# A change to a kernel

A Trainium2 kernel in raw Bass. Each change is traced through the code before it is run; then its result is given, and at the end why.

## The inputs

The reference program's inputs, by name, type and shape:

~~~text
x: float32 [64, 128, 128]
ctx_1024: float32 [64, 77, 128]
fside_Bx16xSxS2_0: float32 [64, 16, 128, 77]
mask_Bx16xSxS2_bk0: bool [64, 16, 128, 77]
mask_Bx1x1xS2_if1: int32 [64, 1, 1, 77]
L0_xattn_Wq: float32 [128, 128]
L0_xattn_bq: float32 [128]
L0_xattn_Wk: float32 [128, 128]
L0_xattn_bk: float32 [128]
L0_xattn_Wv: float32 [128, 128]
L0_xattn_bv: float32 [128]
L0_xattn_W1: float32 [512, 128]
L0_xattn_b1: float32 [512]
L0_xattn_W2: float32 [128, 512]
L0_xattn_b2: float32 [128]
L0_xattn_ln_g: float32 [128]
L0_xattn_ln_b: float32 [128]
L1_xattn_Wq: float32 [128, 128]
L1_xattn_bq: float32 [128]
L1_xattn_Wk: float32 [128, 128]
L1_xattn_bk: float32 [128]
L1_xattn_Wv: float32 [128, 128]
L1_xattn_bv: float32 [128]
L1_xattn_Wo: float32 [128, 128]
L1_xattn_bo: float32 [128]
L1_xattn_gamma: float32 [128]
L1_xattn_beta: float32 [128]
L2_xattn_wv: float32 [8, 8]
L2_xattn_wk: float32 [8, 8]
L2_xattn_wq: float32 [8, 8]
L2_xattn_w_out: float32 [128, 128]
L2_xattn_b_out: float32 [128]
L2_xattn_g1: float32 [128]
L2_xattn_beta1: float32 [128]
L2_xattn_w_ff1: float32 [128, 512]
L2_xattn_b_ff1: float32 [512]
L2_xattn_w_ff2: float32 [512, 128]
L2_xattn_b_ff2: float32 [128]
L2_xattn_g2: float32 [128]
L2_xattn_beta2: float32 [128]
L3_xattn_attn_norm_w: float32 [128]
L3_xattn_to_qkv_w: float32 [128, 3072]
L3_xattn_to_out_w: float32 [1024, 128]
L3_xattn_persist_mem: float32 [16, 16, 64]
L3_xattn_mem_pool_norm_w: float32 [128]
L3_xattn_to_mem_tokens_w: float32 [128, 128]
L3_xattn_ff_norm_w: float32 [128]
L3_xattn_ff_w1: float32 [128, 682]
L3_xattn_ff_b1: float32 [682]
L3_xattn_ff_w2: float32 [341, 128]
L3_xattn_ff_b2: float32 [128]
~~~

## The kernel

This version passes the check below. Parts that the changes do not touch are left out, as marked.

~~~python
from contextlib import ExitStack
from dataclasses import dataclass
import numpy as np
import concourse.bass as bass
from concourse import mybir
F32 = mybir.dt.float32
BF16 = mybir.dt.bfloat16
I32 = mybir.dt.int32
U8 = mybir.dt.uint8
ACT = mybir.ActivationFunctionType
ALU = mybir.AluOpType
AX = mybir.AxisListType
T = 128
D = 128
C = 77
H = 16
DH = D // H
QH = 4
NQ = H // QH
QC = QH * C
VP = 32
FF = 512
NF = FF // 128
GB = 2
DG = 341
NG = 3
KH = 64
HD3 = H * KH
SEG = 64
NM = 16
NPM = 16
PRE = NM + NPM
HC = 4
LN_EPS = 1e-5
RMS_EPS = 1.1920929e-07
MASKED = -3.0e38
@dataclass(frozen=True)
# ... lines 38 to 52 stand in the diff
        self.sems = [new_semaphore(f"{name}_{s}") for s in range(2)] if transfers else [new_semaphore(name)]
        self.before, self.total = {}, 0
        for phase, batches in phases:
            self.before[phase] = self.total
            self.total += batches
    def sem(self, b):
        return self.sems[b.par if self.transfers else 0]
    def count(self, phase, b, part=0):
        before = self.before[phase]
        if self.transfers:
            return (b.pair + (before // 2 + 1)) * (16 * self.transfers)
        return b.pair * (2 * self.parts) + ((b.par + before) * self.parts + part + 1)
# ... lines 65 to 81 stand in the diff
def build_layers(nc, a, out):
    NB = a["x"].shape[0]
    PAIRS = NB // 2
    GROUPS = NB // GB
    with ExitStack() as ctx:
        def sb(name, shape, dt=F32):
            return ctx.enter_context(nc.sbuf_tensor("sb_" + name, shape, dt))
        def slots(name, shape, dt=F32, n=2):
            return [sb(f"{name}{s}", shape, dt) for s in range(n)]
        def sem(name):
            return ctx.enter_context(nc.semaphore(name))
        def scratch(name, shape):
            return nc.dram_tensor("scratch_" + name, shape, F32, kind="Internal").ap()
        bank = [ctx.enter_context(nc.psum_tensor(f"bank{i}", [128, 512], F32)) for i in range(8)]
        order = ["A0", "F0", "A1", "A2", "F2", "A3", "F3"]
        source, target = {}, {}
        held = a["x"]
        for ph in order:
            source[ph] = held
            held = out if ph == order[-1] else scratch("after_" + ph, [NB, T, D])
            target[ph] = held
        vmem_dram = scratch("vmem", [NB, HD3])
# ... lines 104 to 124 left out
        cross = {}
        for ph, p in (("A0", "L0_xattn_"), ("A1", "L1_xattn_"), ("A2", "L2_xattn_")):
            w = {k: weight(p + k, [D, D], a[p + k]) for k in ("wq", "wk", "wv")}
            if ph != "A2":
# ... lines 129 to 136 left out
            cross[ph] = w
# ... lines 138 to 141 left out
        for ph, p in (("F0", "L0_xattn_"), ("F2", "L2_xattn_")):
# ... lines 143 to 148 left out
        ffw["F2"] |= {"g": row_everywhere("L2_xattn_g2"), "b": row_everywhere("L2_xattn_beta2")}
# ... lines 150 to 219 left out
        sumT = sb("sumT", [D, NB])
        kmemT = sb("kmemT", [128, H // 2, NB])
# ... lines 222 to 265 left out
        def event(name, phases, parts=1, transfers=0):
            return Event(sem, name, [(ph, NB if ph[0] == "A" else GROUPS) for ph in phases], parts, transfers)
        CROSS = ["A0", "A1", "A2"]
        X_loaded = event("X_loaded", CROSS, transfers=1)
        ctx_loaded = event("ctx_loaded", CROSS, transfers=1)
        weights_loaded = event("weights_loaded", ["A1"], transfers=2)
        keymask_loaded = event("keymask_loaded", ["A2"], transfers=1)
        keybias_made = event("keybias_made", ["A2"])
# ... lines 274 to 284 left out
        s_weighted = event("s_weighted", ["A1"], parts=NQ)
        s_masked = event("s_masked", ["A1"], parts=NQ)
# ... lines 287 to 296 left out
        oT_made = event("oT_made", ["A1", "A2"])
        oT_kept = event("oT_kept", ["A1", "A2"])
        proj_made = event("proj_made", ["A1", "A2"])
# ... lines 300 to 308 left out
        FFS = ["F0", "F2", "F3"]
# ... lines 310 to 313 left out
        PLAIN = ["F0", "F2"]
# ... lines 315 to 321 left out
        fstats_made = event("fstats_made", ["F2", "F3"], parts=GB)
        fmv_made = event("fmv_made", ["F2"], parts=GB)
        fcentred = event("fcentred", ["F2"], parts=GB)
        fvar_made = event("fvar_made", ["F2"])
        frstd_made = event("frstd_made", ["F2", "F3"])
        fz_made = {ph: event("fz_made_" + ph, [ph]) for ph in FFS[1:]}
        fzg_made = event("fzg_made", ["F2"])
        fy_made = event("fy_made", ["F2"])
        fy_stored = sem("fy_stored")
        fy_before = {ph: k * GROUPS for k, ph in enumerate(FFS)}
# ... lines 332 to 368 left out
        y3_made = event("y3_made", ["A3"])
        y3_stored = event("y3_stored", ["A3"], transfers=1)
        SCALE = {"A0": DH ** -0.5, "A1": DH ** -0.5, "A2": D ** -0.5}
        scores_bank = bank[0:2]
        pT_bank = bank[2:4]
        att_bank = bank[4]
        kv_bank = bank[5]
        x_bank = bank[6]
        out_bank = bank[7]
        K_COL, V_COL, Q_COL = 0, 128, 128
        def quarter(ap, c):
            return ap[:, c * QC:(c + 1) * QC]
        def by_head(ap):
            return ap.rearrange("p (h k) -> p h k", k=C)
        def spread(col, n):
            return col.unsqueeze(2).to_broadcast([col.shape[0], col.shape[1], n])
        def phase_before(ph):
            return order[order.index(ph) - 1] if ph != order[0] else None
        def two_before(b, c):
            return (b if c >= 2 else b + -1), (c - 2) % NQ
# ... lines 389 to 395 stand in the diff
                if prev in FFS:
# ... lines 397 to 405 stand in the diff
                    if (b + -2).exists:
                        sp.wait_ge(s_masked.sem(b + -2), s_masked.count(ph, b + -2, NQ - 1))
# ... lines 408 to 414 stand in the diff
                if has(2):
                    load(b + 2)
                if ph == "A0":
                    load_rest(sp, b)
                if has(-2):
                    sp.wait_ge(y_made.sem(b + -2), y_made.count(ph, b + -2))
                    sp.dma_start(at(target[ph], b + -2).rearrange("b t d -> (b t) d"), y_s[(b + -2).par][:]).then_inc(y_stored.sem(b + -2), 16)
            return NB, step
        def cross_tensor(pe, ph):
            w = cross[ph]
            def project_context(b):
                if (b + -1).exists:
                    pe.wait_ge(k_kept.sem(b + -1), k_kept.count(ph, b + -1))
                    pe.wait_ge(v_kept.sem(b + -1), v_kept.count(ph, b + -1))
                pe.wait_ge(ctx_loaded.sem(b), ctx_loaded.count(ph, b))
                nc.tensor.matmul(kv_bank[:, K_COL:K_COL + C], w["wk"][:], ctx_s[b.par][:], start=True, stop=True)
                nc.tensor.matmul(kv_bank[0:C, V_COL:V_COL + D], ctx_s[b.par][:], w["wv"][:], start=True, stop=True).then_inc(kv_made.sem(b), 1)
            def transpose_x(b):
                pe.wait_ge(X_loaded.sem(b), X_loaded.count(ph, b))
                if (b + -1).exists:
# ... lines 435 to 439 left out
            def scores(b, c):
                pe.wait_ge(kblk_made.sem(b), kblk_made.count(ph, b, c))
                if c == 0:
                    pe.wait_ge(q_kept.sem(b), q_kept.count(ph, b))
                    if ph == "A2":
                        pe.wait_ge(keybias_made.sem(b), keybias_made.count(ph, b))
                done = s_weighted if ph == "A1" else shifted
# ... lines 447 to 450 left out
                mm = nc.tensor.matmul(dst, qT_s[b.par][:], quarter(kblk_s[b.par], c), start=True, stop=(ph == "A1"))
                if ph == "A0":
                    mm = nc.tensor.matmul(dst, identb[:], causal[:], start=False, stop=True)
                if ph == "A2":
# ... lines 455 to 491 left out
            def step(b, has):
                if has(0):
                    scores(b, 3)
                if has(1):
                    project_queries(b + 1)
                if has(0):
                    transpose_p(b, 0)
                if has(-1):
                    attend(b + -1, 3)
                if has(1):
                    scores(b + 1, 0)
                if has(0):
                    transpose_p(b, 1)
                    attend(b, 0)
                if has(-1):
                    back(b + -1)
                if has(1):
                    scores(b + 1, 1)
                if has(0):
                    transpose_p(b, 2)
                    attend(b, 1)
                if has(-1) and ph != "A0":
                    transpose_o(b + -1)
                if has(2):
                    project_context(b + 2)
                if has(1):
                    scores(b + 1, 2)
                if has(2):
                    transpose_x(b + 2)
                if has(0):
                    transpose_p(b, 3)
# ... lines 523 to 529 stand in the diff
                act.wait_ge(shifted.sem(b), shifted.count(ph, b, c))
                old, old_c = two_before(b, c)
                if old.exists:
                    act.wait_ge(pT_made.sem(old), pT_made.count(ph, old, old_c))
                nc.scalar.activation(p_s[c % 2][:], shifted_s[c % 2][:], ACT.Exp, scale=SCALE[ph]).then_inc(exp_made.sem(b), 1)
            def keep_pT(b, c):
                act.wait_ge(pT_made.sem(b), pT_made.count(ph, b, c))
                old, old_c = two_before(b, c)
                if old.exists:
                    act.wait_ge(att_made.sem(old), att_made.count(ph, old, old_c))
                nc.scalar.activation(pT_s[c % 2][:], pT_bank[c % 2][0:C, :], ACT.Copy).then_inc(pT_kept.sem(b), 1)
            def keep_k(b):
                act.wait_ge(kv_made.sem(b), kv_made.count(ph, b))
                if (b + -2).exists:
                    act.wait_ge(kblk_made.sem(b + -2), kblk_made.count(ph, b + -2, NQ - 1))
                src = kv_bank[:, K_COL:K_COL + C]
                if ph == "A2":
                    nc.scalar.activation(kT_s[b.par][:], src, ACT.Copy).then_inc(k_kept.sem(b), 1)
                else:
                    nc.scalar.activation(kT_s[b.par][:], src, ACT.Identity, bias=w["bk"][:, 0:1]).then_inc(k_kept.sem(b), 1)
            def keep_xT(b):
# ... lines 551 to 554 left out
            def keep_q(b):
# ... lines 556 to 558 left out
                if ph == "A2":
# ... lines 560 to 567 left out
            def keep_oT(b):
# ... lines 569 to 571 left out
                if ph == "A1" and (b + -2).exists:
                    act.wait_ge(y_stored.sem(b + -2), y_stored.count(ph, b + -2))
                nc.scalar.activation(oT_s[b.par][:], out_bank[:, 0:T], ACT.Copy).then_inc(oT_kept.sem(b), 1)
            def step(b, has):
                if has(0):
                    exps(b, 1)
                if has(1):
                    keep_q(b + 1)
                if has(0):
                    keep_pT(b, 0)
                if has(-1):
                    keep_att(b + -1)
                if has(0):
                    exps(b, 2)
                    keep_pT(b, 1)
                    exps(b, 3)
                    keep_pT(b, 2)
                if has(-1) and ph != "A0":
                    keep_oT(b + -1)
                if has(2):
                    keep_k(b + 2)
                if has(1):
                    exps(b + 1, 0)
                if has(2):
# ... lines 596 to 602 stand in the diff
                dve.wait_ge(s_made.sem(b), s_made.count(ph, b, c))
                src = by_head(scores_bank[c % 2][:, 0:QC])
                nc.vector.tensor_reduce(max_s[c % 2][:], src, AX.X, ALU.max).then_inc(max_made.sem(b), 1)
                dve.wait_ge(max_made.sem(b), max_made.count(ph, b, c))
                old, old_c = two_before(b, c)
                if old.exists:
                    dve.wait_ge(exp_made.sem(old), exp_made.count(ph, old, old_c))
                nc.vector.tensor_tensor(by_head(shifted_s[c % 2][:]), src, spread(max_s[c % 2][:], C), ALU.subtract)\
                    .then_inc(shifted.sem(b), 1)
            def weigh(b, c):
                dve.wait_ge(s_made.sem(b), s_made.count(ph, b, c))
                if c == 0:
                    dve.wait_ge(weights_loaded.sem(b), weights_loaded.count(ph, b))
                nc.vector.tensor_tensor(prod_s[c % 2][:], scores_bank[c % 2][:, 0:QC], quarter(side_s[b.par], c), ALU.mult)\
                    .then_inc(s_weighted.sem(b), 1)
            def mask(b, c):
                dve.wait_ge(s_weighted.sem(b), s_weighted.count(ph, b, c))
                old, old_c = two_before(b, c)
                if old.exists:
                    dve.wait_ge(shifted.sem(old), shifted.count(ph, old, old_c))
                nc.vector.scalar_tensor_tensor(scored_s[c % 2][:], quarter(mask_s[b.par], c), MASKED, prod_s[c % 2][:],
# ... lines 624 to 627 left out
            def keep_v(b):
# ... lines 629 to 634 left out
                if ph != "A1":
                    nc.vector.tensor_copy(dst, src).then_inc(v_kept.sem(b), 1)
                    if ph == "A0":
                        nc.vector.tensor_reduce(sumT[:, bass.ds(b.pair * 2 + b.par, 1)], ctx_s[b.par][:], AX.X, ALU.add).then_inc(ctx_summed.sem(b), 1)
# ... lines 639 to 687 left out
            def step_weighted(b, has):
# ... lines 689 to 725 left out
                    offset(b + -2)
            def step(b, has):
                if has(-2):
                    sums(b + -2)
                    statistics(b + -2)
                if has(0):
                    shift(b, 3)
                if has(-2):
                    aggregate(b + -2)
                if has(1):
                    shift(b + 1, 0)
                    keep_v(b + 1)
                if has(-1):
                    invert(b + -1)
                    normalise(b + -1)
                if has(1):
                    shift(b + 1, 1)
                if has(-2):
                    centre(b + -2)
                if has(2) and ph == "A2":
# ... lines 746 to 752 stand in the diff
                pool.wait_ge(k_kept.sem(b), k_kept.count(ph, b))
                if (b + -2).exists:
                    pool.wait_ge(s_made.sem(b + -2), s_made.count(ph, b + -2, c))
                nc.gpsimd.tensor_tensor(by_head(quarter(kblk_s[b.par], c)), kT_s[b.par][:].unsqueeze(1).to_broadcast([D, QH, C]),
                                        spread(headmask[:, c * QH:(c + 1) * QH], C), ALU.mult).then_inc(kblk_made.sem(b), 1)
            def shift(b, c):
                pool.wait_ge(max_made.sem(b), max_made.count(ph, b, c))
                old, old_c = two_before(b, c)
                if old.exists:
                    pool.wait_ge(exp_made.sem(old), exp_made.count(ph, old, old_c))
                nc.gpsimd.tensor_tensor(by_head(shifted_s[c % 2][:]), by_head(scored_s[c % 2][:]), spread(max_s[c % 2][:], C), ALU.subtract)\
                    .then_inc(shifted.sem(b), 1)
            def residual(b):
                pool.wait_ge(X_loaded.sem(b), X_loaded.count(ph, b))
                if (b + -2).exists:
                    pool.wait_ge(sum_made.sem(b + -2), sum_made.count(ph, b + -2))
                nc.gpsimd.tensor_tensor(xb_s[b.par][:], x_s[b.par][:], w["bo"][:], ALU.add).then_inc(xb_made.sem(b), 1)
            def rstd(b):
                pool.wait_ge(mv_made.sem(b), mv_made.count(ph, b))
                nc.gpsimd.tensor_tensor(var_s[b.par][:], mv_s[b.par][:, 1:2], ln_eps[:, 0:1], ALU.add).then_inc(var_made.sem(b), 1)
# ... lines 773 to 783 left out
            def step(b, has):
                weighted = ph == "A1"
                if has(0):
                    residual(b)
                if has(0) and weighted:
                    shift(b, 3)
                if has(1):
                    block_keys(b + 1, 2)
                if has(-2):
                    rstd(b + -2)
                if has(1) and weighted:
                    shift(b + 1, 0)
                if has(1):
                    block_keys(b + 1, 3)
                if has(-2) and not weighted:
                    affine(b + -2)
                if has(1) and weighted:
                    shift(b + 1, 1)
                if has(2):
                    block_keys(b + 2, 0)
                if has(2):
# ... lines 805 to 811 stand in the diff
        fo_bank = bank[6:8]
        def chunks(ph):
            return 2 * NG if ph == "F3" else NF
        def chunk_before(ph, g, j, n):
            j -= n
            return (g, j) if j >= 0 else (g + -1, j + chunks(ph))
        def chunk_bank(ph, g, j):
            return fh_bank[(chunks(ph) * g.par + j) % 4][:, 0:FT]
        def pair_of(ap, g):
            return at(ap, g, GB).rearrange("b t d -> t b d")
        def ff_sync(sp, ph):
            late = 2 if ph == "F2" else 1
            taken = fz_made[ph] if ph == "F3" else fxT_made[ph]
            def step(g, has):
                if has(2):
                    n = g + 2
                    if (n + -2).exists:
                        sp.wait_ge(taken.sem(n + -2), taken.count(ph, n + -2))
                    if (n + -2).exists:
                        sp.wait_ge(fxb_made[ph].sem(n + -2), fxb_made[ph].count(ph, n + -2))
                    stored = y3_stored if ph == "F3" else y_stored
                    even, odd = (Batch(n.pair * 2 + n.par, k) for k in range(2))
                    sp.wait_ge(stored.sem(even), stored.count(phase_before(ph), even))
                    sp.wait_ge(stored.sem(odd), stored.count(phase_before(ph), odd))
                    sp.dma_start(fx_s[n.par][:], pair_of(source[ph], n)).then_inc(fx_loaded.sem(n), 16)
                if has(-late):
                    p = g + -late
                    done = fy_made if ph == "F2" else ft_made
                    sp.wait_ge(done.sem(p), done.count(ph, p))
                    sp.dma_start(pair_of(target[ph], p), (fy_s if ph == "F2" else ft_s)[p.par][:]).then_inc(fy_stored, 16)
            return GROUPS, step
        def ff_tensor(pe, ph):
# ... lines 844 to 882 left out
            def step(g, has):
                if has(0):
                    hidden(g)
                if has(1):
                    transpose_x(g + 1)
                if has(-1):
                    down(g + -1)
            drive(pe, GROUPS, step)
        def ff_scalar(act, ph):
# ... lines 892 to 897 left out
            def activate(g):
                for j in range(0, chunks(ph), 2 if ph == "F3" else 1):
# ... lines 900 to 906 left out
                    else:
                        if (g + -2).exists:
                            act.wait_ge(fo_made.sem(g + -2), fo_made.count(ph, g + -2))
                        nc.scalar.activation(fh_s[g.par][:, j, :], src, ACT.Gelu if ph == "F0" else ACT.Relu,
                                             bias=ffw[ph]["b1"][:, j:j + 1]).then_inc(hidden_kept.sem(g), 1)
            def step(g, has):
                if has(0):
                    activate(g)
                if has(1):
                    keep_xT(g + 1)
            drive(act, GROUPS, step)
        def ff_vector(dve, ph):
# ... lines 919 to 938 left out
            def total(g):
                dve.wait_ge(fo_made.sem(g), fo_made.count(ph, g))
                dve.wait_ge(fxb_made[ph].sem(g), fxb_made[ph].count(ph, g))
                if ph == "F2":
                    if (g + -2).exists:
                        dve.wait_ge(fz_made[ph].sem(g + -2), fz_made[ph].count(ph, g + -2))
                else:
                    if not (ph == "F0" and g.first):
                        dve.wait_ge(fy_stored, (g.pair * 2 + (g.par + fy_before[ph])) * 16)
# ... lines 948 to 971 left out
            def step(g, has):
                if has(1) and ph == "F3":
                    norm(g + 1)
                if has(0) and ph == "F3":
                    gate(g)
                if has(2) and ph == "F3":
                    squares(g + 2)
                if has(-1):
                    total(g + -1)
                    if ph == "F2":
                        layernorm(g + -1)
            drive(dve, GROUPS, step, reach=2)
        def ff_gpsimd(pool, ph):
# ... lines 985 to 992 left out
            def rstd(g):
                done = fstats_made if ph == "F3" else fmv_made
                pool.wait_ge(done.sem(g), done.count(ph, g, GB - 1))
                if ph == "F2":
# ... lines 997 to 1001 left out
            def affine(g):
# ... lines 1003 to 1005 left out
                pool.wait_ge(fy_stored, (g.pair * 2 + (g.par + fy_before[ph])) * 16)
                nc.gpsimd.tensor_tensor(fy_s[g.par][:], fn_s[g.par][:], every(ffw[ph]["b"]), ALU.add).then_inc(fy_made.sem(g), 1)
            def step(g, has):
                if has(2) and ph == "F3":
                    rstd(g + 2)
                if has(1):
                    residual(g + 1)
                if has(-1) and ph == "F2":
                    rstd(g + -1)
                    affine(g + -1)
            drive(pool, GROUPS, step, reach=2)
# ... lines 1017 to 1025 left out
        def self_sync(sp):
            def tokens(ap, b):
                return at(ap, b).rearrange("b t d -> (b t) d")
            def step(b, has):
                if has(2):
                    n = b + 2
                    if b.exists:
                        sp.wait_ge(xn_made.sem(b), xn_made.count(ph3, b))
                    sp.wait_ge(fy_stored, (n.pair + (fy_before["F2"] + 1)) * 16)
                    sp.dma_start(x_s[n.par][:], tokens(source[ph3], n)).then_inc(x3_loaded.sem(n), 16)
                if has(1):
                    n = b + 1
                    if (n + -2).exists:
                        sp.wait_ge(att3_made.sem(n + -2), att3_made.count(ph3, n + -2, 1))
                    mem = at(vmem_dram, n).rearrange("b (g k d) -> (b k) g d", k=4, d=KH)
                    for k in range(4):
                        sp.dma_start(vpre_s[n.par][PRE * k:PRE * k + NM, :, k, :],
                                     mem[k:k + 1].to_broadcast([NM, H // 4, KH])).then_inc(vpre_loaded.sem(n), 16)
                    if (n + -2).exists:
                        sp.wait_ge(y3_made.sem(n + -2), y3_made.count(ph3, n + -2))
                    sp.dma_start(xb_s[n.par][:], tokens(source[ph3], n)).then_inc(xr_loaded.sem(n), 16)
                if has(-1):
                    sp.wait_ge(y3_made.sem(b + -1), y3_made.count(ph3, b + -1))
                    sp.dma_start(tokens(target[ph3], b + -1), y_s[(b + -1).par][:]).then_inc(y3_stored.sem(b + -1), 16)
            return NB, step
        def self_tensor(pe):
# ... lines 1052 to 1085 left out
            def scores(b, h):
# ... lines 1087 to 1100 left out
                for c in range(HC):
                    for r, s_bank in enumerate((s_even, s_odd)):
# ... lines 1103 to 1156 left out
            def step(b, has):
                if has(0):
                    scores(b, 0)
                if has(-1):
                    transpose_p(b + -1, 1, has(0))
                if has(0):
                    project(b, "q", 1)
                    project(b, "k", 1)
                if has(-1):
                    attend(b + -1, 1)
                if has(0):
                    project(b, "v", 1)
                    turn(b, "q", 1)
                    project_more_values(b, 1)
                if has(-1):
                    project_out(b + -1, has(0))
                if has(0):
                    turn(b, "k", 1)
                if has(1):
                    transpose_x(b + 1)
                if has(0):
                    scores(b, 1)
                    transpose_p(b, 0, has(1))
                if has(1):
                    project(b + 1, "q", 0)
                    project(b + 1, "k", 0)
                if has(0):
                    attend(b, 0)
                if has(1):
                    project(b + 1, "v", 0)
                    turn(b + 1, "q", 0)
                    project_more_values(b + 1, 0)
                    turn(b + 1, "k", 0)
            drive(pe, NB, step)
        def self_scalar(act):
# ... lines 1192 to 1225 left out
            def step(b, has):
                if has(-1):
                    keep_p(b + -1, 1)
                if has(0):
                    exps(b, 0)
                if has(-1):
                    keep_att(b + -1, 1)
                if has(0):
                    keep_turned(b, 1)
                    keep_v(b, 1)
                if has(1):
                    keep_xT(b + 1)
                if has(0):
                    keep_p(b, 0)
                    exps(b, 1)
                    keep_att(b, 0)
                if has(1):
                    keep_turned(b + 1, 0)
                    keep_v(b + 1, 0)
            drive(act, NB, step)
# ... lines 1246 to 1256 left out
        def self_vector(dve):
# ... lines 1258 to 1277 left out
            def shift(b, h):
                dve.wait_ge(s3_made.sem(b), s3_made.count(ph3, b, h))
                for r, s_bank in enumerate((s_even, s_odd)):
# ... lines 1281 to 1289 left out
                for r, s_bank in enumerate((s_even, s_odd)):
# ... lines 1291 to 1329 left out
            def step(b, has):
                if has(1):
                    squares(b + 1)
                if has(0):
                    shift(b, 0)
                    rope(b, "q", 1)
                if has(1):
                    norm(b + 1)
                if has(0):
                    rope(b, "k", 1)
                    denominators(b, 0)
                if has(-1):
                    residual(b + -1)
                if has(0):
                    shift(b, 1)
                if has(1):
                    rope(b + 1, "q", 0)
                    rope(b + 1, "k", 0)
                if has(0):
                    denominators(b, 1)
            drive(dve, NB, step)
        def self_gpsimd(pool):
# ... lines 1352 to 1368 left out
            def prefix_keys(b):
                if (b + -2).exists:
                    pool.wait_ge(s3_made.sem(b + -2), s3_made.count(ph3, b + -2, 1))
                mem = kmemT[:, :, bass.ds(b.pair * 2 + b.par, 1)].unsqueeze(2).to_broadcast([128, H // 2, 2, NM])
# ... lines 1373 to 1375 left out
            def step(b, has):
                if has(1):
                    rms(b + 1)
                if has(0):
                    add_queries(b, 1)
                    normalise(b, 0)
                if has(1):
                    prefix_keys(b + 1)
                    add_queries(b + 1, 0)
                if has(0):
                    normalise(b, 1)
            drive(pool, NB, step)
        mean, square, normed, scaled = slots("pooled", [NB, D], n=4)
        pool_var = slots("pool_var", [NB, 1], n=3)
        poolT = sb("poolT", [D, NB])
        memT = sb("memT", [D, NB])
        vmem_sb = sb("vmem", [NB, HD3])
# ... lines 1393 to 1403 left out
        def load_rest(sp, b):
            n = 2 * b.pair + b.par + 1 if isinstance(b.pair, int) else PORTIONS
# ... lines 1406 to 1410 left out
        def turn_sums(pe):
            pe.wait_ge(ctx_summed.sems[0], NB)
            nc.tensor.transpose(turn_bank[0:NB, 0:D], sumT[:], ident[:]).then_inc(sums_turned, 1)
        def pool_vector(dve):
            dve.wait_ge(sums_turned, 1)
            nc.vector.tensor_scalar(mean[:], turn_bank[0:NB, 0:D], 1.0 / C, None, ALU.mult).then_inc(pool_step, 1)
# ... lines 1417 to 1421 left out
            nc.vector.tensor_tensor(scaled[:], normed[:], pool_norm[0:NB, :], ALU.mult).then_inc(pool_step, 1)
        def pool_gpsimd(pool):
# ... lines 1424 to 1426 left out
            nc.gpsimd.tensor_tensor(pool_var[2][:], pool_var[1][:], minus_half[0:NB, 0:1], ALU.pow).then_inc(pool_step, 1)
        def memory_tensor(pe):
            pe.wait_ge(pool_step, 6)
            nc.tensor.transpose(bank[0][:, 0:NB], scaled[:], ident[0:NB, 0:NB]).then_inc(mem_poolT, 1)
            pe.wait_ge(mem_poolT_kept, 1)
            nc.tensor.matmul(bank[1][:, 0:NB], wmem[:], poolT[:], start=True, stop=True).then_inc(mem_tok, 1)
            pe.wait_ge(mem_tok_kept, 1)
            for c in range(H // 2):
                nc.tensor.matmul(bank[2][:, c * NB:(c + 1) * NB], wqkv[:, HD3 + c * 128:HD3 + (c + 1) * 128], memT[:], start=True, stop=True)
            for n in range(2):
                mm = nc.tensor.matmul(bank[3 + n][0:NB, :], memT[:], wqkv[:, 2 * HD3 + n * 512:2 * HD3 + (n + 1) * 512], start=True, stop=True)
            mm.then_inc(mem_kv, 1)
            pe.wait_ge(mem_kv_kept, 3)
        def memory_scalar(act):
            act.wait_ge(mem_poolT, 1)
            nc.scalar.activation(poolT[:], bank[0][:, 0:NB], ACT.Copy).then_inc(mem_poolT_kept, 1)
            act.wait_ge(mem_tok, 1)
            nc.scalar.activation(memT[:], bank[1][:, 0:NB], ACT.Copy).then_inc(mem_tok_kept, 1)
            act.wait_ge(mem_kv, 1)
            nc.scalar.activation(kmemT[:].rearrange("p c b -> p (c b)"), bank[2][:, 0:H // 2 * NB], ACT.Copy).then_inc(mem_kv_kept, 1)
            for n in range(2):
                nc.scalar.activation(vmem_sb[:, n * 512:(n + 1) * 512], bank[3 + n][0:NB, :], ACT.Copy).then_inc(mem_kv_kept, 1)
        def memory_sync(sp):
            sp.wait_ge(mem_kv_kept, 3)
            sp.dma_start(vmem_dram, vmem_sb[:]).then_inc(mem_stored, 16)
            sp.wait_ge(mem_stored, 16)
        def scale_weights(dve):
# ... lines 1454 to 1465 stand in the diff
                    by_self(eng)
        def rest_loaded(eng):
            eng.wait_ge(loaded, 16 * N_LOADS)
        block = ctx.enter_context(nc.Block())
        N_ZERO = 5
        N_FIRST = 16 * len(first_loads)
        @block.sync
        def _(sp):
            for dst, src in first_loads:
                sp.dma_start(dst[:], src).then_inc(first_loaded, 16)
            def steps(ph):
# ... lines 1477 to 1487 stand in the diff
                sp.wait_ge(y_stored.sems[slot], y_stored.total_count)
                sp.wait_ge(y3_stored.sems[slot], y3_stored.total_count)
            sp.wait_ge(fy_stored, 16 * GROUPS * len(FFS))
        @block.tensor
        def _(pe):
            pe.wait_ge(first_loaded, N_FIRST)
            pe.wait_ge(zeroed, N_ZERO)
            pe.wait_ge(masks_made, 2)
            def before_self(pe):
                pe.wait_ge(presets, 6)
# ... lines 1498 to 1508 stand in the diff
                nc.vector.memset(v_s[s][:], 0.0).then_inc(setup, 1)
            dve.wait_ge(setup, 2)
            for s in range(2):
                nc.vector.memset(v_s[s][:].rearrange("p (h v) -> p h v", v=VP)[:, :, DH:DH + 1], 1.0).then_inc(zeroed, 1)
            nc.vector.memset(onesb[:], 1.0).then_inc(zeroed, 1)
            nc.vector.memset(minus_half[:], -0.5).then_inc(zeroed, 1)
            nc.vector.memset(ln_eps[:], LN_EPS).then_inc(zeroed, 1)
            for s in range(2):
                nc.vector.memset(dense_s[s][:], 0.0).then_inc(presets, 1)
                nc.vector.memset(kpre_s[s][:], 0.0).then_inc(presets, 1)
                nc.vector.memset(vpre_s[s][:], 0.0).then_inc(presets, 1)
            dve.wait_ge(first_loaded, N_FIRST)
            dve.wait_ge(zeroed, N_ZERO)
            nc.vector.tensor_copy(identb[:], ident[:]).then_inc(masks_made, 1)
            nc.vector.tensor_copy(causal[:], causal32).then_inc(masks_made, 1)
            def before_ff(dve):
                dve.wait_ge(loaded, 16 * N_LOADS)
                dve.wait_ge(presets, 6)
                nc.vector.tensor_copy(tri[:], tri32).then_inc(masks_made, 1)
            phases(dve, cross_vector, ff_vector, self_vector, {"F0": before_ff, "A1": pool_vector, "F2": scale_weights})
        @block.gpsimd
        def _(pool):
            pool.wait_ge(first_loaded, N_FIRST)
            pool.wait_ge(zeroed, N_ZERO)
            phases(pool, cross_gpsimd, ff_gpsimd, self_gpsimd, {"F0": rest_loaded, "A1": pool_gpsimd})
def lay_out(i):
    f = lambda x: np.ascontiguousarray(np.asarray(x))
    NB = i["x"].shape[0]
    a = {"x": f(i["x"])}
    a["ctxT"] = f(np.transpose(i["ctx_1024"], (0, 2, 1)))
    a["side"] = f(np.transpose(i["fside_Bx16xSxS2_0"], (0, 2, 1, 3))).reshape(NB, T, H * C)
    a["mask"] = f(np.transpose(i["mask_Bx16xSxS2_bk0"], (0, 2, 1, 3))).reshape(NB, T, H * C)
    a["keymask"] = f(i["mask_Bx1x1xS2_if1"]).reshape(NB, C)
# ... lines 1542 to 1604 left out
~~~

## The check

Each version is built for the chip and then run in the instruction-level simulator with its race detector on. The run must end, and the outputs must be finite and agree with the reference within bounds. A version can fail by a data race, a semaphore race, a deadlock, NaN or inf, wrong values, a read of memory that it has not written, or a refusal by the build. The simulator fills memory that was never written with NaN and refuses most reads of bytes that still belong to an earlier tile. The race detector takes semaphore waits and drains, with what follows from them, as order. Queue order serves between TensorE's matmuls and transposes, except in the row-tile case below; on another engine it does not order a compute instruction's write after an earlier compute instruction's read, whatever the distance. It also counts as data races, when nothing orders them, two engines on one PSUM bank and 32-partition quadrant, reads included; two matmuls from different row tiles of one tiling mode into one bank and quadrant; and two Pool instructions in which different Q7 cores both read or both write the same 16 partitions, the cores being counted from each operand's start partition. A wait on an engine's compute instruction covers its earlier compute instructions. Most reads of SBUF or PSUM bytes last written under another tensor's name are refused, padding included.

## Change 1, to the kernel above

~~~diff
--- before.py
+++ after.py
@@ -38,15 +38,16 @@
 class Batch:
     pair: object
     par: int
+    carries: bool = False
     @property
     def exists(self):
-        return not isinstance(self.pair, int) or self.pair >= 0
+        return self.carries or not isinstance(self.pair, int) or self.pair >= 0
     @property
     def first(self):
         return isinstance(self.pair, int) and (self.pair, self.par) == (0, 0)
     def __add__(self, k):
         p = self.par + k
-        return Batch(self.pair + p // 2 if p // 2 else self.pair, p % 2)
+        return Batch(self.pair + p // 2 if p // 2 else self.pair, p % 2, self.carries)
 class Event:
     def __init__(self, new_semaphore, name, phases, parts=1, transfers=0):
         self.parts, self.transfers = parts, transfers
@@ -65,17 +66,19 @@
     @property
     def total_count(self):
         return self.total // 2 * 16 * self.transfers
-def drive(eng, n, step, reach=1, ahead=None, begun=False):
+def drive(eng, n, step, reach=1, begun=0, carries=False, ahead=None, ahead_from=0):
     lo, hi = 2 * reach, n - 2
-    static = lambda t: step(Batch(t // 2, t % 2), lambda k: 0 <= t + k < n)
-    for t in range(0 if begun else -reach, lo):
+    static = lambda t: step(Batch(t // 2, t % 2, carries), lambda k: 0 <= t + k < n)
+    for t in range(begun - reach, lo):
         static(t)
     with eng.Fori(lo // 2, hi // 2) as i:
         for par in range(2):
             step(Batch(i, par), lambda k: True)
     for t in range(hi, n + reach):
-        if ahead and t >= n:
+        if ahead and ahead_from == n and t >= n:
             ahead(t - n - reach)
+        if ahead and ahead_from < n:
+            ahead(t - n)
         static(t)
 def at(ap, b, per=1):
     return ap[bass.ds((b.pair * 2 + b.par) * per, per)]
@@ -389,7 +392,7 @@
         def cross_sync(sp, ph):
             prev = phase_before(ph)
             def load(b):
-                if (b + -2).exists or prev in cross:
+                if (b + -2).exists:
                     done = ctx_summed if ph == "A0" else kv_made
                     sp.wait_ge(done.sem(b + -2), done.count(ph, b + -2))
                 sp.dma_start(ctx_s[b.par][:], at(a["ctxT"], b).rearrange("b d k -> (b d) k")).then_inc(ctx_loaded.sem(b), 16)
@@ -397,9 +400,9 @@
                     sp.wait_ge(fy_stored, (b.pair + (fy_before[prev] + 1)) * 16)
                 elif prev:
                     sp.wait_ge(y_stored.sem(b), y_stored.count(prev, b))
-                if (b + -2).exists or prev in cross:
+                if (b + -2).exists:
                     sp.wait_ge(xT_made.sem(b + -2), xT_made.count(ph, b + -2))
-                if (b + -2).exists or prev in cross:
+                if (b + -2).exists:
                     sp.wait_ge(xb_made.sem(b + -2), xb_made.count(ph, b + -2))
                 sp.dma_start(x_s[b.par][:], at(source[ph], b).rearrange("b t d -> (b t) d")).then_inc(X_loaded.sem(b), 16)
                 if ph == "A1":
@@ -408,7 +411,7 @@
                     sp.dma_start(side_s[b.par][:], at(a["side"], b).rearrange("b t n -> (b t) n")).then_inc(weights_loaded.sem(b), 16)
                     sp.dma_start(mask_s[b.par][:], at(a["mask"], b).rearrange("b t n -> (b t) n")).then_inc(weights_loaded.sem(b), 16)
                 if ph == "A2":
-                    if (b + -2).exists:
+                    if not isinstance(b.pair, int) or b.pair > 0:
                         sp.wait_ge(keybias_made.sem(b + -2), keybias_made.count(ph, b + -2))
                     sp.dma_start(keymask_s[b.par][:], at(a["keymask"], b)).then_inc(keymask_loaded.sem(b), 16)
             def step(b, has):
@@ -523,7 +526,7 @@
                     attend(b, 2)
                 if has(-1) and ph != "A0":
                     project_out(b + -1)
-            drive(pe, NB, step, reach=2)
+            return NB, step
         def cross_scalar(act, ph):
             w = cross[ph]
             def exps(b, c):
@@ -596,7 +599,7 @@
                     keep_xT(b + 2)
                 if has(0):
                     keep_pT(b, 3)
-            drive(act, NB, step, reach=2)
+            return NB, step
         def cross_vector(dve, ph):
             w = cross[ph]
             def shift(b, c):
@@ -746,7 +749,7 @@
                     key_bias(b + 2)
                 if has(1):
                     shift(b + 1, 2)
-            drive(dve, NB, step_weighted if ph == "A1" else step, reach=2)
+            return NB, step_weighted if ph == "A1" else step
         def cross_gpsimd(pool, ph):
             w = cross[ph]
             def block_keys(b, c):
@@ -805,7 +808,7 @@
                     block_keys(b + 2, 1)
                 if has(1) and weighted:
                     shift(b + 1, 2)
-            drive(pool, NB, step, reach=2)
+            return NB, step
         FT = GB * T
         fx_bank = bank[0:2]
         fh_bank = bank[2:6]
@@ -1454,12 +1457,17 @@
             dve.wait_ge(mem_kv, 1)
             nc.vector.tensor_scalar(wqkv[:], wqkv[:], attn_norm[:, 0:1], None, ALU.mult).then_inc(weights_scaled, 1)
             nc.vector.tensor_scalar(w1g[:], w1g[:], ff_norm[:, 0:1], None, ALU.mult).then_inc(weights_scaled, 1)
+        def ahead_of(n, step, carries):
+            return lambda t: step(Batch(t // 2, t % 2, carries), lambda d: 0 <= t + d < n)
         def phases(eng, by_cross, by_ff, by_self, before):
-            for ph in order:
+            for k, ph in enumerate(order):
                 if ph in before:
                     before[ph](eng)
                 if ph in cross:
-                    by_cross(eng, ph)
+                    n, step = by_cross(eng, ph)
+                    carries, carried = phase_before(ph) in cross, order[k + 1] in cross
+                    ahead = ahead_of(*by_cross(eng, order[k + 1]), True) if carried else None
+                    drive(eng, n, step, reach=2, begun=4 if carries else 0, carries=carries, ahead=ahead)
                 elif ph[0] == "F":
                     by_ff(eng, ph)
                 else:
@@ -1477,11 +1485,10 @@
                 return cross_sync(sp, ph) if ph in cross else ff_sync(sp, ph) if ph in FFS else self_sync(sp)
             for k, ph in enumerate(order):
                 n, step = steps(ph)
-                ahead = None
-                if k + 1 < len(order):
-                    n_next, step_next = steps(order[k + 1])
-                    ahead = lambda t: step_next(Batch(t // 2, t % 2), lambda d: 0 <= t + d < n_next)
-                drive(sp, n, step, reach=2, ahead=ahead, begun=k > 0)
+                carries, carried = ph == "A2", ph == "A1"
+                ahead = ahead_of(*steps(order[k + 1]), carried) if k + 1 < len(order) else None
+                drive(sp, n, step, reach=2, begun=(4 if carries else 2) if k else 0, carries=carries, ahead=ahead,
+                      ahead_from=0 if carried else n)
                 if ph == "A2":
                     memory_sync(sp)
             for slot in range(2):
@@ -1498,11 +1505,11 @@
                 pe.wait_ge(masks_made, 3)
                 pe.wait_ge(weights_scaled, 2)
             phases(pe, cross_tensor, ff_tensor, self_tensor,
-                   {"F0": rest_loaded, "A1": turn_sums, "A2": memory_tensor, "A3": before_self})
+                   {"F0": rest_loaded, "A1": turn_sums, "F2": memory_tensor, "A3": before_self})
         @block.scalar
         def _(act):
             act.wait_ge(first_loaded, N_FIRST)
-            phases(act, cross_scalar, ff_scalar, self_scalar, {"F0": rest_loaded, "A2": memory_scalar})
+            phases(act, cross_scalar, ff_scalar, self_scalar, {"F0": rest_loaded, "F2": memory_scalar})
         @block.vector
         def _(dve):
             for s in range(2):
~~~

### Trace

1. The diff in order.
   - `Batch` gains `carries`. It makes `exists` true for negative pairs and travels through `__add__`.
   - `drive` takes `begun` as a count of steps, plus `carries`, `ahead` and `ahead_from`. With `ahead_from < n` it calls `ahead(t - n)` before `static(t)` for t = n-2..n+1.
   - `cross_sync.load` drops `or prev in cross` from three conditions and spells out the keybias condition by pair.
   - The four compute builders of a cross phase return `NB, step` rather than driving.
   - `phases` drives the cross phases, with A2 carried from A1.
   - The sync block gets the same carry for A1 to A2 and keeps the old two-step lead elsewhere.
   - `memory_tensor` and `memory_scalar` move from before A2 to before F2.
   - No buffer, bank, semaphore or shape is new.

2. Step coverage. For A1, t = n-2, n-1, n, n+1 calls A2 steps -2, -1, 0, 1. A2 then starts at `range(begun - reach, lo)` = range(2, 4), giving steps 2 and 3, and the loop follows from 4. Each A2 step occurs once. On sync, the non-carried phases use `ahead_from == n`, so t = n and n+1 call steps -2 and -1, and `begun` = 2 starts at 0. Nothing is lost or doubled. In `phases`, `order[k + 1]` is only read for cross phases, the last of which is A2 followed by F2, so the index stays in range.

3. Counts through a carried batch. For A2 batch 0, b + -1 is Batch(-1, 1, True). For an event over `CROSS` with one part, `before["A2"]` is 2·NB and `count` gives -2 + (1 + 2·NB) + 1 = 2·NB. That is the last increment of A1, batch n-1. So a carried wait is a real wait on A1's batch n-1, and b + -2 names A1's batch n-2. The dropped `or prev in cross` is replaced by `carries`. For A1, prev is F0, and for A0 it is None, so neither was affected. Loading A2's batch 0 keeps its waits.

4. Keybias. `keybias_made` has phase A2 only, so batch -2 would have a count at or below zero. The new condition `b.pair > 0` skips static batches 0 and 1 and waits for batch 2 on; loop batches wait too. This closes.

5. Sync at t = n-2. A2 step -2 runs `load(0)`, whose waits include kv_made, xT_made and xb_made of A1 batch n-2. PE's `project_context(n-2)` and `transpose_x(n-2)` belong to step n-4, and Pool's `residual(n-2)` to step n-2. The last of these makes sync wait in A1's tail before the store of batch n-4. Pool's ahead step -2 comes in front of `residual(n-2)`: it holds `block_keys(0, 0)` and `block_keys(0, 1)`, which wait for `k_kept` of A2 batch 0. That needs ACT's `keep_k(0)`, which needs PE's `project_context(0)`, which needs `ctx_loaded` of A2 batch 0. The context DMA is issued in `load` ahead of the xb_made wait, so that link alone does not block. It does need PE to pass `project_context(0)`.

6. PE at t = n-2. `ahead(-2)` runs first. In step -2 only `has(2)` is true, so PE issues `project_context(0)` then `transpose_x(0)` for A2, and only afterwards `static(n-2)` of A1. In a normal step the order is different: `scores(b, 3)`, `project_queries(b + 1)`, `transpose_p(b, 0)`, `attend(b + -1, 3)` and more all stand in front of `project_context(b + 2)`. Question: does `project_context(0)` wait for something that follows from `static(n-2)`?

7. Two of its waits are `pe.wait_ge(k_kept.sem(b + -1), ...)` and `pe.wait_ge(v_kept.sem(b + -1), ...)`, now both active because `exists` is true, both for A1 batch n-1. `k_kept(n-1)` comes from ACT's `keep_k(n-1)`, issued in step n-3 under `has(2)`, where it needs `kv_made(n-1)` from PE step n-3 and `kblk_made(n-3, 3)` from Pool step n-4. That wait closes.

8. `v_kept(n-1)` comes from DVE's `keep_v(n-1)`. V has two buffers, `v_s[s]` for s in range(2), so batch n-1 writes the slot that batch n-3 used. The last use of that slot is `attend(n-3, 3)`. On PE this is `if has(-1): attend(b + -1, 3)` in step n-2, which lies in `static(n-2)`, behind `project_context(0)`. The body of `keep_v` (629 to 634) is left out. A write of the slot that did not wait for that read would be a race in the passing version, so the write must follow `attend(n-3, 3)`.

9. The circle is then: PE at `project_context(0)` waits for `v_kept(n-1)`; DVE's `keep_v(n-1)` needs `attend(n-3, 3)`; PE reaches `attend(n-3, 3)` only after `project_context(0)`. In a normal step the attend comes first, which is why the same wait is harmless there. The Trainium skill's TensorE page lets PE pull weight loads ahead but keeps matmuls in program order, so PE cannot step past the blocked wait.

10. A second route to the same stop. The printed unweighted DVE step puts `shift(b, 3)` and `shift(b + 1, 0)` before `keep_v(b + 1)`. A1 uses `step_weighted`, whose lines are left out. If it keeps that order, `weigh(n-2, 3)` waits for `s_made(n-2, 3)`, made by PE's `scores(n-2, 3)` at the head of `static(n-2)`, also behind the block. This is supporting evidence only.

11. `transpose_x(0)` has the same shape. It writes `x_bank`, guarded by a left-out wait on batch b + -1, while `project_queries(n-1)` is in `static(n-2)`. If the guard is `q_kept(n-1)`, it blocks as well. The line is not shown, so it is not needed for the verdict.

12. The moved memory blocks. `memory_tensor` and `memory_scalar` now run after A2, `memory_sync` still follows A2 on sync, and DVE's `scale_weights` waits for `mem_kv` before F2. The readers in A3 come later, and `before_self` waits for `weights_scaled`. No cycle is visible here, and execution would not reach it.

13. Weighing. Coverage and semaphore arithmetic are consistent, so the carried waits are exact, and that makes the early `project_context(0)` fatal. PE waits at A1's step n-2 for a V copy that cannot be made before PE's own later attend. No timing avoids it, and no access before that point changed its order harmfully. The one left-out link is the slot wait in `keep_v`, which the two-slot buffer demands. The expected result is a hang near the end of A1, with every engine waiting.

Verdict before the run: it deadlocks (chance of passing: 6 in 100).

### Result

The version deadlocked.

~~~text
DeadlockException: Deadlock detected!
simulate(): machine quiescent with 5 timeline(s) still parked — deadlock:
  Core 0: DVE waits for SP, SP waits for PL, PL waits for DVE.
  The program has branches, so an instruction said to be still to come may never run.
  Core 0: DVE is stuck at I-7502 (EventSemaphore, just before kernel.py:648): keymask_loaded_0 (Sem121) is 0 and must be >= 16. SP I-476 (DMACopy, kernel.py:416) would add 16, but comes 1 instruction after I-475, where SP is stuck; 3 more instructions would add to it.
  Core 0: SP is stuck at I-475 (DMACopy, kernel.py:407): xb_made (Sem133) is 126 and must be >= 127. PL I-9448 (TensorTensor, kernel.py:772) adds 1 on each pass of its loop, and PL is stuck in that loop at I-9562; 11 more instructions would add to it.
  Core 0: PL is stuck at I-9562 (EventSemaphore, just before kernel.py:766): max_made (Sem137) is 506 and must be >= 507. DVE I-7512 (TensorReduce, kernel.py:630) would add 1, but comes 6 instructions after I-7502, where DVE is stuck; 37 more instructions would add to it.
  Core 0: ACT is stuck at I-5607 (EventSemaphore, just before kernel.py:550): kv_made (Sem124) is 128 and must be >= 129. PE I-2487 (Matmult, kernel.py:434) would add 1, but comes 2 instructions after I-2485, where PE is stuck; 7 more instructions would add to it.
  Core 0: PE is stuck at I-2485 (EventSemaphore, just before kernel.py:433): v_kept (Sem127) is 127 and must be >= 128. DVE I-7528 (TensorTensor, kernel.py:643) would add 1, but comes 16 instructions after I-7502, where DVE is stuck; 8 more instructions would add to it.
~~~

## Trying a fix

PE's stop on v_kept is the wait named in step 9, but the reported circle is another, with the same source: `drive` calls `ahead(t - n)` before `static(t)`. With NB = 64, DVE at t = 62 first meets `key_bias(0)` of A2, which waits for keymask_loaded_0. SP stands in `load(0)` at xb_made >= 127, that is 64 + 63, `residual(62)` of A1. Pool reaches it in step 62 but is still in loop step 61, at `shift(62, 2)`: max_made 507 = 256 + 248 + 3. DVE makes that maximum in `static(62)`, behind `key_bias(0)`. Counts suffer too: Pool would add kblk_made for A2 before `block_keys(63, 2)` and `block_keys(63, 3)`. Each engine must finish A1's step before A2's paired step; one order in `drive` supplies this for all five.

~~~diff
--- before.py
+++ after.py
@@ -78,7 +78,7 @@
         if ahead and ahead_from == n and t >= n:
             ahead(t - n - reach)
+        static(t)
         if ahead and ahead_from < n:
             ahead(t - n)
-        static(t)
 def at(ap, b, per=1):
     return ap[bass.ds((b.pair * 2 + b.par) * per, per)]
~~~

DVE makes max (62, 2) before `key_bias(0)`, so Pool reaches `residual(62)`, SP loads the key mask, and `keep_v(63)` frees PE. Pool's later `shift(63, 2)` needs DVE's step 63, but `residual(62)` stands before it, so no new circle shows. On each engine, A1's increments of a semaphore now precede A2's increments of it. The risk is a left-out guard in A2 on an event that lacks A1, or a race between the phases' different vector and Pool work. Passing is likelier than not. Chance of passing: 72 in 100.

The patched version passed the check.

The run confirms that placing A2's paired step behind `static(t)` lets the program end without a deadlock or a reported race, though the patched version was not run on a chip. It cures the fault and keeps the carried waits and the early start; it gives up only having A2's step in front of A1's paired one. The try's "must" says more than the run shows: only the one order, moved on all five engines at once, was run.

## Why change 1 failed

The deciding rule comes from the code and the message: a wait placed ahead of work that its own fulfilment needs never ends. Before the change, the compute engines drove A1 to its end before A2, and SP began A2's loads only at t = n, so on the compute engines no A2 wait stood in front of A1 work. On SP `load(0)` stood in front of the store of batch n-2, but none of its waits needed that store.

A chip would hang too: the waits are real, and the Trainium skill (Debugging Trainium Hangs) names unsatisfiable semaphore waits as a cause.

The trace in hindsight. The deadlock came, but the trace reached it through another cycle than the one reported. Its general point in step 6, A2's step -2 ahead of `static(n-2)`, is the real root, and step 5 found that SP waits for Pool's `residual(n-2)`. It never followed `key_bias(0)` on DVE; step 4 tested only the counts of SP's wait on `keybias_made`. Step 13 is also wrong that the semaphore arithmetic is consistent: on Pool, `block_keys(0, 0)` and `block_keys(0, 1)` of A2 would add to `kblk_made` before `block_keys(63, 2)` and `block_keys(63, 3)` of A1, so the increments would not stand for the blocks that the waits name.

Steps 8 and 9 put PE against `keep_v(n-1)`. PE is indeed stuck there, but DVE is stopped earlier, at the keymask wait. Whether `attend(n-3, 3)` would close a second cycle rests on the left-out `keep_v` body; the run did not test it alone. The patched version keeps the early `project_context(0)` and puts it behind `static(n-2)`, which clears both routes. Steps 10 and 11 rest on left-out lines.

To carry over. When the first steps of a next phase are moved ahead of a phase's last steps on several engines, follow each early wait, loads on the sync queue included, through every engine and see that it never reaches work queued behind itself.
